# Decay-matrix path of the SSD step reworked: row broadcast loaded straight into a two-deep lm buffer, in-place min on VectorE, subtraction moved into the ScalarE Exp bias

A Trainium2 kernel in raw Bass, reviewed for correctness before it was run.

## The reference

~~~python
import numpy as np
import jax
import jax.numpy as jnp
def _softmax(x, axis=-1):
    return jax.nn.softmax(x, axis=axis)
def _gelu(x):
    return jax.nn.gelu(x, approximate=True)
def _silu(x):
    return jax.nn.silu(x)
def _sigmoid(x):
    return jax.nn.sigmoid(x)
def _layernorm(x, axis=-1, eps=1e-05):
    m = jnp.mean(x, axis=axis, keepdims=True)
    v = jnp.var(x, axis=axis, keepdims=True)
    return (x - m) / jnp.sqrt(v + eps)
def _scatter_add(tgt, idx, src, axis=0):
    return tgt.at[idx].add(src)
def _segment_sum(src, seg, n):
    return jax.ops.segment_sum(src, seg, n)
kernel_name = 'mk_recurrent_d1_jaxref_r8_1e2448'
def setup_inputs(seed: int=0):
    np.random.seed(seed)
    _w = jnp.asarray
    def _L0_attn_setup():
        import jax, jax.numpy as jnp
        import numpy as np
        H_SIZE = 512
        NH = 128
        HD = 64
        SS = 128
        K = 4
        NG = 8
        CHUNK = 128
        INTER = NH * HD
        CONV_DIM = INTER + 2 * NG * SS
        PROJ = INTER + CONV_DIM + NH
        DT_MIN, DT_MAX = (0.001, 100.0)
        EPS = 1e-05
        GROUP = INTER // NG
        def _ssd(x, Bm, Cm, D, dt, dt_bias):
            Bsz, S, H, P = x.shape
            N = Bm.shape[-1]
            A = -jnp.arange(1, H + 1, dtype=jnp.float32)
            dt = jnp.clip(jax.nn.softplus(dt + dt_bias), DT_MIN, DT_MAX)
            rep = H // Bm.shape[2]
            Bh = jnp.repeat(Bm, rep, axis=2)
            Ch = jnp.repeat(Cm, rep, axis=2)
            nc, L = (S // CHUNK, CHUNK)
            xc = x.reshape(Bsz, nc, L, H, P)
            dtc = dt.reshape(Bsz, nc, L, H)
            Bc = Bh.reshape(Bsz, nc, L, H, N)
            Cc = Ch.reshape(Bsz, nc, L, H, N)
            dA = jnp.swapaxes(dtc, 2, 3) * A[None, None, :, None]
            cs = jnp.cumsum(dA, axis=-1)
            seg = cs[..., :, None] - cs[..., None, :]
            tri = jnp.tril(jnp.ones((L, L), dtype=bool))
            Lmat = jnp.where(tri, jnp.exp(seg), 0.0)
            xdt = xc * dtc[..., None]
            scores = jnp.einsum('bclhn,bcshn->bchls', Cc, Bc) * Lmat
            Ydiag = jnp.einsum('bchls,bcshp->bclhp', scores, xdt)
            decay_states = jnp.exp(cs[..., -1:] - cs)
            states = jnp.einsum('bclhn,bchl,bclhp->bchpn', Bc, decay_states, xdt)
            chunk_decay = jnp.exp(cs[..., -1])
            def step(carry, inp):
                st, cd = inp
                new = carry * cd[:, :, None, None] + st
                return (new, carry)
            st_seq = jnp.moveaxis(states, 1, 0)
            cd_seq = jnp.moveaxis(chunk_decay, 1, 0)
            init = jnp.zeros_like(st_seq[0])
            _, prev = jax.lax.scan(step, init, (st_seq, cd_seq))
            prev = jnp.moveaxis(prev, 0, 1)
            Yoff = jnp.einsum('bclhn,bchpn,bchl->bclhp', Cc, prev, jnp.exp(cs))
            Y = (Ydiag + Yoff).reshape(Bsz, S, H, P) + x * D[None, None, :, None]
            return Y
        key = jax.random.key(seed)
        ks = jax.random.split(key, 5)
        s = 0.02
        return {'hidden_states': jax.random.normal(ks[0], (1, 256, H_SIZE), jnp.float32), 'in_proj_w': jax.random.normal(ks[1], (PROJ, H_SIZE), jnp.float32) * s, 'conv_w': jax.random.normal(ks[2], (CONV_DIM, 1, K), jnp.float32) * 0.1, 'conv_b': jnp.zeros((CONV_DIM,), jnp.float32), 'dt_bias': jnp.ones((NH,), jnp.float32), 'D': jnp.ones((NH,), jnp.float32), 'norm_w': jnp.ones((INTER,), jnp.float32), 'out_proj_w': jax.random.normal(ks[3], (H_SIZE, INTER), jnp.float32) * s}
    _L0_attn_in = _L0_attn_setup()
    def _L0_ffn_setup():
        import jax, jax.numpy as jnp
        import numpy as np
        GROUP = 64
        def dequant_q40(w, s, out_features, in_features):
            msb = w >> 4
            lsb = (w & 15 ^ 8) - 8
            g = jnp.concatenate([msb, lsb], axis=1).reshape(-1, GROUP)
            deq = g.astype(s.dtype) * s[:, None]
            return deq.reshape(out_features, in_features)
        key = jax.random.key(seed)
        ks = jax.random.split(key, 7)
        dim, hidden = (512, 1376)
        B, S = (2, 256)
        def packed(k, din, dout):
            return jax.random.randint(k, (din * dout // GROUP // 2, GROUP), -128, 128, dtype=jnp.int32)
        def scales(k, din, dout):
            return (jax.random.uniform(k, (din * dout // GROUP,), dtype=jnp.float32) + 0.5) * 0.01
        x = jax.random.normal(ks[0], (B, S, dim), dtype=jnp.float32)
        w1 = packed(ks[1], dim, hidden)
        s1 = scales(ks[2], dim, hidden)
        w2 = packed(ks[3], hidden, dim)
        s2 = scales(ks[4], hidden, dim)
        w3 = packed(ks[5], dim, hidden)
        s3 = scales(ks[6], dim, hidden)
        return {'x': x, 'w1': w1, 's1': s1, 'w2': w2, 's2': s2, 'w3': w3, 's3': s3}
    _L0_ffn_in = _L0_ffn_setup()
    _d = {'L0_attn_hidden_states': _L0_attn_in['hidden_states'], 'L0_attn_in_proj_w': _L0_attn_in['in_proj_w'], 'L0_attn_conv_w': _L0_attn_in['conv_w'], 'L0_attn_conv_b': _L0_attn_in['conv_b'], 'L0_attn_dt_bias': _L0_attn_in['dt_bias'], 'L0_attn_D': _L0_attn_in['D'], 'L0_attn_norm_w': _L0_attn_in['norm_w'], 'L0_attn_out_proj_w': _L0_attn_in['out_proj_w'], 'L0_ffn_w1': _L0_ffn_in['w1'], 'L0_ffn_s1': _L0_ffn_in['s1'], 'L0_ffn_w2': _L0_ffn_in['w2'], 'L0_ffn_s2': _L0_ffn_in['s2'], 'L0_ffn_w3': _L0_ffn_in['w3'], 'L0_ffn_s3': _L0_ffn_in['s3']}
    _x0 = _d['L0_attn_hidden_states']
    _d['L0_attn_hidden_states'] = jax.random.normal(jax.random.fold_in(jax.random.key(seed), 1), (2, 512, 512), dtype=_x0.dtype)
    del _x0
    return _d
def reference(L0_attn_hidden_states, L0_attn_in_proj_w, L0_attn_conv_w, L0_attn_conv_b, L0_attn_dt_bias, L0_attn_D, L0_attn_norm_w, L0_attn_out_proj_w, L0_ffn_w1, L0_ffn_s1, L0_ffn_w2, L0_ffn_s2, L0_ffn_w3, L0_ffn_s3):
    def _L0_attn_ref(hidden_states, in_proj_w, conv_w, conv_b, dt_bias, D, norm_w, out_proj_w):
        import jax, jax.numpy as jnp
        import numpy as np
        H_SIZE = 512
        NH = 128
        HD = 64
        SS = 128
        K = 4
        NG = 8
        CHUNK = 128
        INTER = NH * HD
        CONV_DIM = INTER + 2 * NG * SS
        PROJ = INTER + CONV_DIM + NH
        DT_MIN, DT_MAX = (0.001, 100.0)
        EPS = 1e-05
        GROUP = INTER // NG
        def _ssd(x, Bm, Cm, D, dt, dt_bias):
            Bsz, S, H, P = x.shape
            N = Bm.shape[-1]
            A = -jnp.arange(1, H + 1, dtype=jnp.float32)
            dt = jnp.clip(jax.nn.softplus(dt + dt_bias), DT_MIN, DT_MAX)
            rep = H // Bm.shape[2]
            Bh = jnp.repeat(Bm, rep, axis=2)
            Ch = jnp.repeat(Cm, rep, axis=2)
            nc, L = (S // CHUNK, CHUNK)
            xc = x.reshape(Bsz, nc, L, H, P)
            dtc = dt.reshape(Bsz, nc, L, H)
            Bc = Bh.reshape(Bsz, nc, L, H, N)
            Cc = Ch.reshape(Bsz, nc, L, H, N)
            dA = jnp.swapaxes(dtc, 2, 3) * A[None, None, :, None]
            cs = jnp.cumsum(dA, axis=-1)
            seg = cs[..., :, None] - cs[..., None, :]
            tri = jnp.tril(jnp.ones((L, L), dtype=bool))
            Lmat = jnp.where(tri, jnp.exp(seg), 0.0)
            xdt = xc * dtc[..., None]
            scores = jnp.einsum('bclhn,bcshn->bchls', Cc, Bc) * Lmat
            Ydiag = jnp.einsum('bchls,bcshp->bclhp', scores, xdt)
            decay_states = jnp.exp(cs[..., -1:] - cs)
            states = jnp.einsum('bclhn,bchl,bclhp->bchpn', Bc, decay_states, xdt)
            chunk_decay = jnp.exp(cs[..., -1])
            def step(carry, inp):
                st, cd = inp
                new = carry * cd[:, :, None, None] + st
                return (new, carry)
            st_seq = jnp.moveaxis(states, 1, 0)
            cd_seq = jnp.moveaxis(chunk_decay, 1, 0)
            init = jnp.zeros_like(st_seq[0])
            _, prev = jax.lax.scan(step, init, (st_seq, cd_seq))
            prev = jnp.moveaxis(prev, 0, 1)
            Yoff = jnp.einsum('bclhn,bchpn,bchl->bclhp', Cc, prev, jnp.exp(cs))
            Y = (Ydiag + Yoff).reshape(Bsz, S, H, P) + x * D[None, None, :, None]
            return Y
        Bsz, S, _ = hidden_states.shape
        proj = hidden_states @ in_proj_w.T
        gate, xBC, dt = jnp.split(proj, [INTER, INTER + CONV_DIM], axis=-1)
        xBC_t = jnp.swapaxes(xBC, 1, 2)
        conv = jax.lax.conv_general_dilated(xBC_t, conv_w, window_strides=(1,), padding=[(K - 1, 0)], feature_group_count=CONV_DIM)
        conv = conv + conv_b[None, :, None]
        xBC = jax.nn.silu(jnp.swapaxes(conv, 1, 2))
        x, Bm, Cm = jnp.split(xBC, [INTER, INTER + NG * SS], axis=-1)
        y = _ssd(x.reshape(Bsz, S, NH, HD), Bm.reshape(Bsz, S, NG, SS), Cm.reshape(Bsz, S, NG, SS), D, dt, dt_bias)
        y = y.reshape(Bsz, S, INTER)
        yg = y * jax.nn.silu(gate)
        yg_g = yg.reshape(Bsz, S, NG, GROUP)
        rstd = jax.lax.rsqrt(jnp.mean(jnp.square(yg_g), axis=-1, keepdims=True) + EPS)
        out = (yg_g * rstd).reshape(Bsz, S, INTER) * norm_w
        return out @ out_proj_w.T
    def _L0_ffn_ref(x, w1, s1, w2, s2, w3, s3):
        import jax, jax.numpy as jnp
        import numpy as np
        GROUP = 64
        def dequant_q40(w, s, out_features, in_features):
            msb = w >> 4
            lsb = (w & 15 ^ 8) - 8
            g = jnp.concatenate([msb, lsb], axis=1).reshape(-1, GROUP)
            deq = g.astype(s.dtype) * s[:, None]
            return deq.reshape(out_features, in_features)
        dim = x.shape[-1]
        hidden = w1.shape[0] * w1.shape[1] * 2 // dim
        W1 = dequant_q40(w1, s1, hidden, dim)
        W3 = dequant_q40(w3, s3, hidden, dim)
        W2 = dequant_q40(w2, s2, dim, hidden)
        a = jnp.einsum('bsd,hd->bsh', x, W1)
        b = jnp.einsum('bsd,hd->bsh', x, W3)
        h = jax.nn.silu(a) * b
        return jnp.einsum('bsh,dh->bsd', h, W2)
    x = L0_attn_hidden_states
    xn = _layernorm(x, axis=-1)
    s = _L0_attn_ref(xn, L0_attn_in_proj_w, L0_attn_conv_w, L0_attn_conv_b, L0_attn_dt_bias, L0_attn_D, L0_attn_norm_w, L0_attn_out_proj_w)
    g = _silu(_L0_ffn_ref(xn, L0_ffn_w1, L0_ffn_s1, L0_ffn_w2, L0_ffn_s2, L0_ffn_w3, L0_ffn_s3))
    x = x + s * g
    return x
_drawn_inputs = setup_inputs
def setup_inputs(seed=0):
    import zlib
    import numpy as np
    out = dict(_drawn_inputs(seed))
    spreads = {'L0_attn_conv_b': (0.0, 0.1),
     'L0_attn_dt_bias': (1.0, 0.2),
     'L0_attn_D': (1.0, 0.2),
     'L0_attn_norm_w': (1.0, 0.2)}
    factors = {}
    for name, (base, spread) in spreads.items():
        noise = np.random.default_rng([zlib.crc32(name.encode()), seed]).standard_normal(out[name].shape)
        drawn = base * np.exp(spread * noise) if base else spread * noise
        out[name] = jnp.asarray(drawn.astype(out[name].dtype))
    for name, factor in factors.items():
        out[name] = (out[name] * factor).astype(out[name].dtype)
    return out
~~~

## The kernel before

This version passed the check below.

Parts that the change does not touch are left out, as marked.

~~~python
from contextlib import ExitStack
import concourse.bass as bass
from concourse import mybir
ALU = mybir.AluOpType
ACT = mybir.ActivationFunctionType
F32 = mybir.dt.float32
R32 = mybir.dt.float32r
I32 = mybir.dt.int32
BF16 = mybir.dt.bfloat16
P = 128
SEQS, SEQ, DIM = 2, 512, 512
KT = DIM // P
HEADS, HD = 128, 64
GROUPS, CHUNK = 8, 128
INTER = HEADS * HD
GCH = INTER // GROUPS
HALF = GCH // 2
HH = HALF // HD
NC = SEQ // CHUNK
TT = SEQS * SEQ // P
CONVS = GCH // P + 2
STEPS = 2 * NC
BODIES = SEQS * GROUPS
JOBS = CONVS + 2
NQ = 6
Q_DT, Q_DEC, Q_DR, Q_ECS, Q_CS, Q_CD = range(NQ)
EPS = 1e-5
DT_MIN, DT_MAX = 0.001, 100.0
HIDDEN = 1376
MT = HIDDEN // P
MREST = HIDDEN - MT * P
X_POS = [0, 2, 4, 5, 6, 7, 8, 9]
B_POS, C_POS = 1, 3
X_JOB = [0, 2, 4, 5, 7, 9, 10, 11]
B_JOB, C_JOB, G_JOB, BT_JOB = 1, 3, 6, 8
class Body:
# ... lines 37 to 44 left out
    def is_number(self, n):
        return isinstance(self.n, int) and self.n == n
def at(body, s, d):
    s += d
    return body.plus(s // STEPS), s % STEPS
# ... lines 50 to 53 left out
FILL, DRAIN = Body(-1, 0, 0), Body(BODIES, 0, 0)
# ... lines 55 to 67 left out
def build(nc, x, w_conv, w_gate, w_out, w_dt, conv_p, norm_p, head_p, consts, w1q, w1s, w3q, w3s,
# ... lines 69 to 71 left out
    cs_d = nc.dram_tensor("cs_d", (TT, HEADS, CHUNK), F32).ap()
    hp_d = nc.dram_tensor("hp_d", (SEQS, 2 * GROUPS, P, NQ, NC, HH), F32).ap()
    mamba_d = nc.dram_tensor("mamba_d", (TT, P, DIM), F32).ap()
    with ExitStack() as ctx:
        def sem(name):
            return ctx.enter_context(nc.semaphore(name))
        def alloc(stack, name, shape, dt=F32):
            return stack.enter_context(nc.sbuf_tensor(name, [P] + shape, dt))
# ... lines 80 to 91 left out
        c_t = alloc(main, "c_t", [SEQ])
        cw_all = alloc(main, "cw_all", [GROUPS, CONVS, 5])
        nw_all = alloc(main, "nw_all", [GROUPS, 8])
        cw = alloc(main, "cw", [CONVS, 5])
        nw = alloc(main, "nw", [8])
        gate_hi = [alloc(main, f"gate_hi{h}", [KT, HALF], R32) for h in range(2)]
        gate_lo = [alloc(main, f"gate_lo{h}", [KT, HALF], R32) for h in range(2)]
        raw_o = alloc(main, "raw_o", [DIM])
        xt = alloc(main, "xt", [8, SEQ])
        gm = alloc(main, "gm", [NC, CHUNK])
        b_tok = alloc(main, "b_tok", [NC, P])
        gate2 = alloc(main, "gate2", [2, HALF])
        lm = alloc(main, "lm", [HH, CHUNK])
        cs_row = alloc(main, "cs_row", [HH, CHUNK])
        hp = [alloc(main, f"hp{h}", [NQ, NC, HH]) for h in range(2)]
        xdt = alloc(main, "xdt", [2, HALF])
        rstd_in = alloc(main, "rstd_in", [2, NC])
        rstd = alloc(main, "rstd", [NC])
        neg_half = alloc(main, "neg_half", [8])
        four_eps = alloc(main, "four_eps", [1])
        pre = ExitStack()
        x_in = alloc(pre, "x_in", [TT, DIM])
        stage = alloc(pre, "stage", [2 * GROUPS, NQ, NC, HH])
        wdt_raw = alloc(pre, "wdt_raw", [KT, P])
        wdt_hi = alloc(pre, "wdt_hi", [KT, P], R32)
        qt = [alloc(pre, f"qt{q}", [TT, CHUNK]) for q in range(NQ)]
# ... lines 118 to 155 left out
        bank = [ctx.enter_context(nc.psum_tensor(f"bank{i}", [P, 512], F32)) for i in range(8)]
# ... lines 157 to 212 left out
        rv_done = sem("rv_done")
        ty_done = sem("ty_done")
        yhi_done = sem("yhi_done")
        ylo_done = sem("ylo_done")
        o_done = sem("o_done")
        part0_done = sem("part0_done")
        part_done = sem("part_done")
        zero_done = sem("zero_done")
        acc_done = sem("acc_done")
        gate_done = sem("gate_done")
        tg_done = sem("tg_done")
        g2_done = sem("g2_done")
        seg_done = sem("seg_done")
        exp_done = sem("exp_done")
        sc_done = sem("sc_done")
        mamba_out = sem("mamba_out")
        q_in = [sem(f"q_in{i}") for i in range(3)]
        sh_in = sem("sh_in")
        nib_done = [sem(f"nib_done{i}") for i in range(3)]
        val_done = [sem(f"val_done{i}") for i in range(3)]
        fhi_done = [sem(f"fhi_done{i}") for i in range(3)]
        flo_done = [sem(f"flo_done{i}") for i in range(3)]
        up_done = sem("up_done")
        fs_done = sem("fs_done")
        fm_done = sem("fm_done")
# ... lines 238 to 246 left out
        N_CHAIN_ACT = 3 * SEQS + 1 + TT
# ... lines 248 to 251 left out
        def _(sp):
# ... lines 253 to 263 left out
                sp.dma_start(raw_c[:, pos % 2, :], w_conv[body.group, pos]).then_inc(rawc_in[pos % 2], 16)
            def load_gate(body, pos):
                wait(sp, wlo_g, 8 * body.n + pos)
                sp.dma_start(raw_g[:, :], w_gate[body.group, pos]).then_inc(rawg_in, 16)
            def load_out(body, pos):
                wait(sp, wlo_o, 8 * body.n + pos)
                sp.dma_start(raw_o[:, :], w_out[body.group, pos]).then_inc(rawo_in, 16)
            def load_hp(body, h):
                wait(sp, t_done, STEPS * (body.n - 1) + NC * h + NC)
                wait(sp, xd_done, STEPS * (body.n - 1) + NC * h + NC)
                sp.dma_start(hp[h][:, :, :, :], hp_d[body.seq, 2 * body.group + h]).then_inc(hp_in[h], 16)
            def load_row(body, s):
                wait(sp, seg_done, HH * (STEPS * body.n + s))
                sp.dma_start(cs_row[:, :, :],
                             cs_d[NC * body.seq + s % NC,
                                  bass.ds(2 * HH * body.group + HH * (s // NC), HH), :].partition_broadcast(P)
                             ).then_inc(row_in, 16)
            def step(body, s):
                for bd, pos in conv_pieces(*at(body, s, 1)) + late_pieces(*at(body, s, 1)):
                    if bd.exists() and not (bd.is_number(0) and pos < 2):
                        load_conv(bd, pos)
                bd, pos = gate_piece(*at(body, s, 1))
                if bd.exists() and not (bd.is_number(0) and pos == 0):
                    load_gate(bd, pos)
                bd, pos = out_piece(*at(body, s, 1))
                if bd.exists() and not (bd.is_number(0) and pos == 0):
# ... lines 290 to 356 left out
        def _(pe):
# ... lines 358 to 364 left out
            def step(body, s):
# ... lines 366 to 371 left out
                if pv.exists():
                    pe.wait_ge(yg_done, n)
                    wait(pe, xdt_done, n + 1 if body.exists() else n)
                    for k in range(4):
                        mm = pe.transpose(ps_t[:, k * P:(k + 1) * P], yt[:, (s - 1) % 2, k * P:(k + 1) * P],
                                          ident[:, :])
                    mm.then_inc(ty_done, 1)
                c, h = s % NC, s // NC
                if body.exists():
                    if body.is_number(0) and s == 0:
                        pe.wait_ge(qt_ev, NQ * SEQS)
                    wait(pe, t_done, n)
                    pe.wait_ge(xdt_done, n + 1)
                    pe.wait_ge(sc_done, n + 1)
                    for j in range(HH):
                        mm = pe.matmul(ps_ydiag[:, j * HD:(j + 1) * HD], lm[:, j, :],
                                       xdt[:, s % 2, j * HD:(j + 1) * HD], start=True, stop=True)
                    if c > 0:
                        if s == 1:
                            pe.wait_ge(clo_done, body.n + 1)
                        pe.wait_ge(slo_done, 6 * body.n + 3 * h + c)
                        l = slice(c * CHUNK, (c + 1) * CHUNK)
                        mm = split_mm(pe, ps_yoff[:, :], [(c_hi[:, l], c_lo[:, l], state_hi[:, :], state_lo[:, :])])
                    mm.then_inc(y_done, 1)
                bd, k = at(body, s, 5)
                if bd.exists() and k < 2:
                    project(bd, (B_POS, C_POS)[k], (B_JOB, C_JOB)[k], 2)
                if nx.exists() and s == 7:
                    wait(pe, a_free, JOBS * nx.n + BT_JOB - 1)
                    for cc in range(NC):
                        t = slice(cc * CHUNK, (cc + 1) * CHUNK)
                        mm = pe.transpose(ps_a[BT_JOB % 2][:, t], b_t[:, t], ident[:, :])
                    mm.then_inc(a_done, 1)
                bd, s1 = at(body, s, 1)
                if bd.exists():
# ... lines 407 to 409 left out
                    if bd.is_number(0) and s1 == 0:
                        pe.wait_ge(qt_ev, NQ * (SEQS - 1) + 1)
                    wait(pe, g2_done, n)
                    t = slice(bd.seq * SEQ + (s1 % NC) * P, bd.seq * SEQ + (s1 % NC + 1) * P)
# ... lines 414 to 433 left out
                if bd.exists():
                    if s1 % NC == 0:
                        pe.wait_ge(conv_done, CONVS * bd.n + X_POS[4 * (s1 // NC) + 3] + 1)
                    if bd.is_number(0) and s1 == 0:
                        pe.wait_ge(qt_ev, NQ * (SEQS - 1) + 2)
                    wait(pe, ylo_done, n)
                    for k in range(4):
                        mm = pe.transpose(ps_t[:, k * P:(k + 1) * P],
                                          xt[:, 4 * (s1 // NC) + k, (s1 % NC) * P:(s1 % NC + 1) * P], ident[:, :])
                    mm.then_inc(tx_done, 1)
                if nx.exists() and s == 6:
                    pe.wait_ge(conv_done, CONVS * nx.n + C_POS + 1)
                    wait(pe, a_free, JOBS * nx.n + G_JOB - 1)
                    for cc in range(NC):
                        t = slice(cc * CHUNK, (cc + 1) * CHUNK)
                        mm = pe.matmul(ps_a[G_JOB % 2][:, t], b_t[:, t], c_t[:, t], start=True, stop=True)
                    mm.then_inc(a_done, 1)
            pe.wait_ge(small_in, 16 * 5)
            for t in range(TT):
                pe.wait_ge(xn_done, t + 1)
                wait(pe, xnlo_done, t - 1)
                for k in range(KT):
                    mm = pe.transpose(ps_a[t % 2][:, k * P:(k + 1) * P], x_in[:, t, k * P:(k + 1) * P], ident[:, :])
                mm.then_inc(xnt_done, 1)
            pe.wait_ge(xnlo_done, TT)
            pe.wait_ge(xnhi_done, TT)
# ... lines 460 to 467 left out
            for b in range(SEQS):
# ... lines 469 to 471 left out
                for q in range(NQ):
                    i = NQ * b + q
                    wait(pe, qt_ev, i - NQ + 1)
                    for c in range(NC):
                        mm = pe.transpose(qt_bank[q][:, c * P:(c + 1) * P], qt[q][:, NC * b + c, :], ident[:, :])
                    mm.then_inc(qt_tr, 1)
            step(FILL, 7)
            def up(m, k, rows, b, i):
# ... lines 480 to 485 left out
                if i == 1:
                    mm.then_inc(up_done, 1)
            def ahead(s):
                if s == 5:
# ... lines 490 to 493 left out
                if s == 7:
                    pe.wait_ge(g2_done, STEPS * BODIES)
                    up(0, 0, P, 1, 0)
            over_bodies(pe, step, ahead)
# ... lines 498 to 505 left out
            for t in range(TT):
# ... lines 507 to 510 left out
                for m, r in enumerate(rows):
# ... lines 512 to 515 left out
                    for i, (a, b) in enumerate(((h_hi, w2_hi), (h_hi, w2_lo), (h_lo, w2_hi))):
                        mm = pe.matmul(bank[4 + t % 4][:, :], a[0:r, m, o], b[0:r, m, :],
                                       start=(m == 0 and i == 0), stop=(m == MT and i == 2))
                mm.then_inc(dn_done, 1)
        @block.scalar
        def _(act):
            def step(body, s):
                n = STEPS * body.n + s
                pp, s2 = at(body, s, -2)
                if pp.exists() and s2 < NC:
# ... lines 526 to 528 left out
                    wait(act, acc_done, NC * (pp.n - 1) + s2 + 1)
                    act.activation(part[:, s2, :], ps_o[:, :], ACT.Copy).then_inc(part0_done, 1)
                if s == 0 and body.exists():
                    act.wait_ge(conv_done, CONVS * body.n + C_POS + 1)
                    wait(act, y_done, n)
                    act.activation(c_hi[:, :], c_t[:, :], ACT.Copy).then_inc(chi_done, 1)
                weights(body, s)
                work(body, s)
            def conv_weights(pieces):
                for bd, pos in pieces:
                    if bd.exists():
# ... lines 540 to 542 left out
                        act.activation(conv_hi[w][:, :, :], raw_c[:, pos % 2, :].rearrange("p (k j) -> p k j", k=KT),
                                       ACT.Copy).then_inc(whi_c, 1)
            def weights(body, s):
                conv_weights(conv_pieces(body, s))
                bd, pos = gate_piece(body, s)
                if bd.exists():
                    act.wait_ge(rawg_in, 16 * (8 * bd.n + pos + 1))
                    wait(act, gate_done, STEPS * (bd.n - 1) + NC * (pos // 4) + NC)
                    act.activation(gate_hi[pos // 4][:, pos % 4, :], raw_g[:, :], ACT.Copy).then_inc(whi_g, 1)
                bd, pos = out_piece(body, s)
                if bd.exists():
# ... lines 554 to 559 left out
                    if pos == 0:
                        act.wait_ge(nw_done, bd.n + 1)
                    act.activation(raw_o[:, :], raw_o[:, :], ACT.Copy, scale=nw[:, pos:pos + 1]).then_inc(wn_o, 1)
                    act.wait_ge(wn_o, 8 * bd.n + pos + 1)
                    wait(act, o_done, STEPS * (bd.n - 1) + NC * (pos // 4) + NC)
                    act.activation(wout_hi[pos // 4][:, pos % 4, :], raw_o[:, :], ACT.Copy).then_inc(whi_o, 1)
            def last_tap(bd, pos, job):
                ci = CONVS * bd.n + pos
                if pos == 0:
                    act.wait_ge(cw_done, bd.n + 1)
                act.wait_ge(a_done, JOBS * bd.n + job + 1)
                wait(act, conv_done, ci - 1)
                act.activation(z[:, pos % 2, :], ps_a[job % 2][:, :], ACT.Identity, scale=cw[:, pos, 3:4],
                               bias=cw[:, pos, 4:5]).then_inc(tap0, 1)
            def sigmoid(bd, pos):
                ci = CONVS * bd.n + pos
                act.wait_ge(taps, 3 * (ci + 1))
                wait(act, conv_done, ci)
                act.activation(sig[:, :], z[:, pos % 2, :], ACT.Tanh).then_inc(th_done, 1)
                act.wait_ge(th_done, ci + 1)
                act.activation(sig[:, :], sig[:, :], ACT.Copy, bias=1.0).then_inc(sig_done, 1)
            def work(body, s):
                n = STEPS * body.n + s
                pv, ps = at(body, s, -1)
                if pv.exists() and ps % NC < NC - 1:
                    act.wait_ge(s_done, 6 * pv.n + 3 * (ps // NC) + ps % NC + 1)
                    wait(act, y_done, n)
                    act.activation(state_hi[:, :], state[:, :], ACT.Copy).then_inc(shi_done, 1)
                cb, k = at(body, s, 5)
                if cb.exists():
                    last_tap(cb, X_POS[k], X_JOB[k])
                if pv.exists():
                    act.wait_ge(ty_done, n)
                    wait(act, o_done, n - 1)
                    act.activation(y_hi[:, :, :], ps_t[:, :].rearrange("p (k j) -> p k j", k=4),
                                   ACT.Copy).then_inc(yhi_done, 1)
                if pv.exists():
                    act.wait_ge(yg_done, n)
                    wait(act, sq_done, n - 1)
                    wait(act, rv_done, 3 * (4 * pv.n + max(ps - NC, 0)))
                    act.activation(junk[:, :], yt[:, (s - 1) % 2, :], ACT.Square,
                                   scale=GCH ** -0.5,
                                   accum_out=rstd_in[:, ps // NC, ps % NC:ps % NC + 1]).then_inc(sq_done, 1)
                if cb.exists():
                    if k in (1, 2):
                        sigmoid(cb, (B_POS, C_POS)[k - 1])
                    sigmoid(cb, X_POS[k])
                if cb.exists() and k == 1:
                    last_tap(cb, C_POS, C_JOB)
                bd, s1 = at(body, s, 1)
                if bd.exists():
                    act.wait_ge(seg_done, HH * (n + 2))
                    act.activation(lm[:, :, :], lm[:, :, :], ACT.Exp).then_inc(exp_done, 1)
                    act.wait_ge(gate_done, n + 2)
                    wait(act, yg_done, n)
                    act.activation(gate2[:, s1 % 2, :], ps_g[:, :], ACT.Tanh, scale=0.5).then_inc(tg_done, 1)
                if cb.exists() and k == 0:
                    last_tap(cb, B_POS, B_JOB)
                if not body.is_number(-1):
                    conv_weights(late_pieces(body, s))
            for t in range(TT):
                act.wait_ge(xnt_done, t + 1)
                act.activation(xn_hi[:, :, t * P:(t + 1) * P],
                               ps_a[t % 2][:, :].rearrange("p (k j) -> p k j", k=KT), ACT.Copy).then_inc(xnhi_done, 1)
            act.wait_ge(wdt_in, 16)
            act.activation(wdt_hi[:, :, :], wdt_raw[:, :, :], ACT.Copy).then_inc(wdt_s, 1)
            weights(FILL, 2)
            weights(FILL, 3)
            half = [slice(NC * b, NC * (b + 1)) for b in range(SEQS)]
            for b in range(SEQS):
                act.wait_ge(dtp_done, b + 1)
                act.activation(qt[Q_DEC][:, half[b], :].rearrange("p c l -> p (c l)"), (ps_s, ps_o)[b][:, :],
                               ACT.Abs, bias=heads[:, 0:1]).then_inc(pa, 1)
            for b in range(SEQS):
                act.wait_ge(pa, b + 1)
                act.activation(qt[Q_DR][:, half[b], :], qt[Q_DEC][:, half[b], :], ACT.Exp, scale=-1.0).then_inc(pa, 1)
            for b in range(SEQS):
                act.wait_ge(pa, SEQS + b + 1)
                act.activation(qt[Q_ECS][:, half[b], :], qt[Q_DR][:, half[b], :], ACT.Ln, bias=1.0).then_inc(pa, 1)
            conv_weights(late_pieces(FILL, 3))
            weights(FILL, 4)
            work(FILL, 3)
            act.wait_ge(pd, 4 * SEQS + TT)
            act.dma_start(cs_d.rearrange("t h l -> h t l"), qt[Q_CS][:, :, :]).then_inc(cs_out, 16)
            act.activation(qt[Q_ECS][:, :, :], qt[Q_CS][:, :, :], ACT.Exp).then_inc(pa, 1)
            for c in range(TT):
                act.activation(qt[Q_DEC][:, c, :], qt[Q_CS][:, c, :], ACT.Exp, bias=qt[Q_CS][:, c, CHUNK - 1:CHUNK],
                               scale=-1.0).then_inc(pa, 1)
            weights(FILL, 5)
            work(FILL, 4)
            for b in range(SEQS):
                if b:
                    for s in (5, 6):
                        weights(FILL, s + 1)
                        work(FILL, s)
                    act.wait_ge(hp_out, 16 * b)
                for q in range(NQ):
                    i = NQ * b + q
                    act.wait_ge(qt_tr, i + 1)
                    act.activation(stage[:, :, q, :, :].rearrange("p u c h -> p c u h"),
                                   qt_bank[q][:, :].rearrange("p (c u h) -> p c u h", c=NC, h=HH),
                                   ACT.Copy).then_inc(qt_ev, 1)
                act.wait_ge(qt_ev, NQ * (b + 1))
                act.dma_start(hp_d[b].rearrange("u p q c h -> p u (q c h)"),
                              stage[:, :, :, :, :].rearrange("p u q c h -> p u (q c h)")).then_inc(hp_out, 16)
            work(FILL, 7)
            def unpack(m, k, rows, parts):
                for i in parts:
                    act.wait_ge(val_done[i], m + 1)
                    if i < 2:
                        wait(act, up_done, 2 * m - 2)
                        act.activation(up_hi[i][k][:, :, 0:rows],
                                       q_s[i][:, :].rearrange("p (k j) -> p k j", k=KT)[:, :, 0:rows],
                                       ACT.Copy).then_inc(fhi_done[i], 1)
                    else:
                        act.activation(w2_hi[0:rows, m, :], q_s[i][0:rows, :], ACT.Copy).then_inc(fhi_done[i], 1)
            def ahead(s):
                if s == 3:
# ... lines 678 to 686 left out
            def hidden(m, k, rows):
# ... lines 688 to 691 left out
                for b in range(SEQS):
                    act.wait_ge(fm_done, 2 * m + b + 1)
                    act.activation(h_hi[0:rows, m, b * SEQ:(b + 1) * SEQ], fh[0:rows, b, :],
                                   ACT.Copy).then_inc(hhi_done, 1)
            staggered(act, unpack, hidden)
            for t in range(TT):
# ... lines 698 to 703 left out
        def _(dve):
            def step(body, s):
# ... lines 706 to 713 left out
                    dve.tensor_copy(cw[:, :, :], cw_all[:, nx.group, :, :]).then_inc(cw_done, 1)
                if s == (3 if nx.is_number(0) else 5) and nx.exists():
                    wait(dve, wn_o, 8 * nx.n)
                    dve.tensor_copy(nw[:, :], nw_all[:, nx.group, :]).then_inc(nw_done, 1)
                if body.exists():
                    dve.wait_ge(tx_done, n + 1)
                    if c == 0:
                        dve.wait_ge(hp_in[h], 16 * (body.n + 1))
                    wait(dve, y_done, n - 1)
                    wait(dve, xd_done, n - 1)
                    dve.tensor_tensor(by_head(xdt[:, s % 2, :]), by_head(ps_t[:, :]), column(hp[h], Q_DT, c),
                                      ALU.mult).then_inc(xdt_done, 1)
                pv, ps = at(body, s, -1)
                pc, ph = ps % NC, ps // NC
                if pv.exists() and pc < NC - 1:
                    si = 6 * pv.n + 3 * ph + pc
                    dve.wait_ge(st_done, si + 1)
                    wait(dve, slo_done, si)
                    wait(dve, shi_done, si)
                    if pc == 0:
                        wait(dve, sd_done, 4 * pv.n + 2 * ph)
                        dve.tensor_copy(state[:, :], ps_s[:, :]).then_inc(s_done, 1)
                    else:
                        dve.wait_ge(sd_done, 4 * pv.n + 2 * ph + pc)
                        dve.tensor_tensor(state[:, :], ps_s[:, :], state[:, :], ALU.add).then_inc(s_done, 1)
# ... lines 739 to 770 left out
                if pv.exists() and pc < NC - 1:
                    dve.wait_ge(shi_done, si + 1)
                    wait(dve, y_done, n)
                    dve.tensor_tensor(state_lo[:, :], state[:, :], state_hi[:, :].bitcast(F32),
                                      ALU.subtract).then_inc(slo_done, 1)
                if cb.exists():
                    conv(cb, X_POS[k], X_JOB[k])
                if pv.exists():
                    dve.wait_ge(yhi_done, n)
                    wait(dve, o_done, n - 1)
                    dve.tensor_tensor(y_lo[:, :, :], ps_t[:, :].rearrange("p (k j) -> p k j", k=4),
                                      y_hi[:, :, :].bitcast(F32), ALU.subtract).then_inc(ylo_done, 1)
                if body.exists():
                    dve.wait_ge(y_done, n + 1)
                    wait(dve, ty_done, n - 1)
                    wait(dve, sq_done, n - 1)
                    if c == 0:
                        dve.tensor_copy(yt[:, s % 2, :], ps_ydiag[:, :]).then_inc(t_done, 1)
                    else:
                        t0 = 6 * body.n + 3 * h + c
                        dve.tensor_tensor(by_head(yt[:, s % 2, :]), by_head(ps_yoff[:, :]),
                                          column(hp[h], Q_ECS, c), ALU.mult).then_inc(t0_done, 1)
                        dve.wait_ge(t0_done, t0)
                        dve.tensor_tensor(yt[:, s % 2, :], ps_ydiag[:, :], yt[:, s % 2, :], ALU.add
                                          ).then_inc(t_done, 1)
                bd, s1 = at(body, s, 1)
                if bd.exists():
                    c1, h1 = s1 % NC, s1 // NC
                    if c1 == 0:
                        dve.wait_ge(hp_in[h1], 16 * (bd.n + 1))
                    dve.wait_ge(row_in, 16 * (n + 2))
                    wait(dve, y_done, n + 1)
                    for j in range(HH):
                        dve.tensor_scalar(lm[:, j, :], cs_row[:, j, :], hp[h1][:, Q_CS, c1, j:j + 1], 0.0,
                                          ALU.subtract, ALU.min).then_inc(seg_done, 1)
                    if s in (4, 5) and isinstance(body.n, int) and body.n % GROUPS == 0:
                        if body.n:
                            dve.wait_ge(mamba_out, 16)
                        else:
                            dve.wait_ge(hp_out, 16 * SEQS)
                        dve.memset(acc[:, 2 * s - 8:2 * s - 6, :], 0.0).then_inc(zero_done, 1)
                if pp.exists() and s2 >= NC:
                    dve.wait_ge(part_done, NC * pp.n + c2 + 1)
                    dve.wait_ge(rv_done, 3 * (NC * pp.n + c2 + 1))
                    dve.wait_ge(zero_done, 2 * (pp.seq + 1))
                    wait(dve, acc_done, NC * pp.n + c2)
                    dve.scalar_tensor_tensor(acc[:, c2, :], part[:, c2, :], rstd[:, c2:c2 + 1],
                                             acc[:, c2, :], ALU.mult, ALU.add).then_inc(acc_done, 1)
                if cb.exists() and k == 1:
                    conv(cb, C_POS, C_JOB)
                if bd.exists():
                    dve.wait_ge(exp_done, n + 2)
                    if s1 == 0:
                        dve.wait_ge(a_free, JOBS * bd.n + G_JOB + 1)
                    dve.tensor_tensor(lm[:, :, :], lm[:, :, :], gm[:, c1, :].unsqueeze(1).broadcast_to((P, HH, CHUNK)),
                                      ALU.mult).then_inc(sc_done, 1)
                    dve.wait_ge(tg_done, n + 2)
                    dve.scalar_tensor_tensor(gate2[:, s1 % 2, :], gate2[:, s1 % 2, :], 1.0, ps_g[:, :], ALU.add,
                                             ALU.mult).then_inc(g2_done, 1)
            for b in range(SEQS):
                for t in range(NC * b, NC * b + NC):
                    dve.wait_ge(x_in_s[t], 16)
                    dve.bn_stats(bn[:, t, :], x_in[:, t, :]).then_inc(bn_done, 1)
                for t in range(NC * b, NC * b + NC):
                    dve.wait_ge(bn_done, NC * b + t + 1)
                    dve.bn_aggr(mv[:, t, :], bn[:, t, :]).then_inc(bn_done, 1)
            for b in range(SEQS):
                dve.wait_ge(lnr_done, 2 * b + 2)
                for t in range(NC * b, NC * b + NC):
                    dve.tensor_scalar(x_in[:, t, :], x_in[:, t, :], mv[:, t, 0:1], ln_r[:, t:t + 1], ALU.subtract,
                                      ALU.mult).then_inc(xn_done, 1)
            dve.wait_ge(small_in, 16 * 5)
            dve.tensor_scalar(cw_all[:, :, :, :], cw_all[:, :, :, :], 0.5, None, ALU.mult).then_inc(cw_half, 1)
            dve.memset(ones[:, :], 1.0).then_inc(pd, 1)
            for t in range(TT):
                dve.wait_ge(xnhi_done, t + 1)
                o = slice(t * P, (t + 1) * P)
                dve.tensor_tensor(xn_lo[:, :, o], ps_a[t % 2][:, :].rearrange("p (k j) -> p k j", k=KT),
                                  xn_hi[:, :, o].bitcast(F32), ALU.subtract).then_inc(xnlo_done, 1)
            dve.wait_ge(wdt_s, 1)
            dve.tensor_tensor(wdt_lo[:, :, :], wdt_raw[:, :, :], wdt_hi[:, :, :].bitcast(F32),
                              ALU.subtract).then_inc(wdtlo_s, 1)
            step(FILL, 2)
            n_pd = 1
# ... lines 855 to 866 left out
            for b in range(SEQS):
                dve.wait_ge(pd, 2 + SEQS + b)
                dve.tensor_scalar(qt[Q_DT][:, half[b], :], qt[Q_DT][:, half[b], :], DT_MIN, DT_MAX, ALU.max,
                                  ALU.min).then_inc(pd, 1)
            n_pd += SEQS
            dve.wait_ge(pd, n_pd)
            dve.tensor_scalar(qt[Q_CD][:, :, :], qt[Q_DT][:, :, :], heads[:, 2:3], None, ALU.mult).then_inc(pd, 1)
            n_pd += 1
            dve.wait_ge(pd, n_pd)
# ... lines 876 to 881 left out
            for b in range(SEQS):
# ... lines 883 to 886 left out
                dve.tensor_scalar(qt[Q_DR][:, half[b], :], qt[Q_DR][:, half[b], :], heads[:, 1:2], None,
                                  ALU.mult).then_inc(pd, 1)
                dve.wait_ge(pa, 3 * SEQS + 1)
                dve.tensor_copy(qt[Q_CD][:, half[b], :],
                                qt[Q_ECS][:, half[b], CHUNK - 1:CHUNK].broadcast_to((P, NC, CHUNK))).then_inc(pd, 1)
                n_pd += 2
                if b == 0:
# ... lines 894 to 896 left out
            def unpack(m, k, rows, parts):
# ... lines 898 to 912 left out
                for i in parts:
                    cols = ([t[:, :].rearrange("p (k j) -> p k j", k=KT)[:, :, 0:rows] for t in (q_raw[i], q_s[i])]
                            if i < 2 else [q_raw[i][0:rows, :], q_s[i][0:rows, :]])
                    dve.wait_ge(nib_done[i], 2 * m + 2)
                    dve.tensor_tensor(cols[1], cols[0], cols[1], ALU.mult).then_inc(val_done[i], 1)
            def ahead(s):
                if s in (3, 4):
# ... lines 920 to 924 left out
            def hidden(m, k, rows):
                for b in range(SEQS):
                    dve.wait_ge(fs_done, 2 * m + b + 1)
                    wait(dve, hlo_done, 2 * m + b - 1)
                    dve.tensor_tensor(fh[0:rows, b, :], bank[4 * k + 2 * b + 1][0:rows, :], fa[0:rows, b, :],
                                      ALU.mult).then_inc(fm_done, 1)
            staggered(dve, unpack, hidden)
            for t in range(TT):
                dve.wait_ge(g_done, t + 1)
                dve.wait_ge(s_in[t % 2], 32 * (t // 2 + 1))
                dve.tensor_tensor(fh[:, t % 2, :], fh[:, t % 2, :], fa[:, t % 2, :], ALU.mult).then_inc(r1_done, 1)
        @block.gpsimd
        def _(pool):
# ... lines 938 to 947 left out
            def conv_weights(pieces):
                for bd, pos in pieces:
                    if bd.exists():
# ... lines 951 to 954 left out
                        pool.tensor_tensor(conv_lo[w][:, :, :],
                                           raw_c[:, pos % 2, :].rearrange("p (k j) -> p k j", k=KT),
                                           conv_hi[w][:, :, :].bitcast(F32), ALU.subtract).then_inc(wlo_c, 1)
            def weights(body, s):
                conv_weights(conv_pieces(body, s))
                bd, pos = gate_piece(body, s)
                if bd.exists():
                    pool.wait_ge(whi_g, 8 * bd.n + pos + 1)
                    pool.tensor_tensor(gate_lo[pos // 4][:, pos % 4, :], raw_g[:, :],
                                       gate_hi[pos // 4][:, pos % 4, :].bitcast(F32), ALU.subtract).then_inc(wlo_g, 1)
                bd, pos = out_piece(body, s)
                if bd.exists():
                    pool.wait_ge(whi_o, 8 * bd.n + pos + 1)
                    pool.tensor_tensor(wout_lo[pos // 4][:, pos % 4, :], raw_o[:, :],
                                       wout_hi[pos // 4][:, pos % 4, :].bitcast(F32), ALU.subtract).then_inc(wlo_o, 1)
            def step(body, s):
                n = STEPS * body.n + s
                c, h = s % NC, s // NC
                if body.exists():
                    pool.wait_ge(xdt_done, n + 1)
                    wait(pool, st_done, 6 * body.n + 3 * h + c)
                    if c == 0:
                        pool.wait_ge(hp_in[h], 16 * (body.n + 1))
                    pool.tensor_tensor(by_head(xw[:, :]), by_head(xdt[:, s % 2, :]), column(hp[h], Q_DEC, c),
                                       ALU.mult).then_inc(xw_done, 1)
                    wait(pool, tadd_done, n)
                    pool.tensor_tensor(by_head(xd[:, :]), by_head(xdt[:, s % 2, :]), column(hp[h], Q_DR, c),
                                       ALU.mult).then_inc(xd_done, 1)
                    if c in (1, 2):
                        pool.wait_ge(slo_done, 6 * body.n + 3 * h + c)
                        pool.tensor_tensor(by_head(state[:, :]), by_head(state[:, :]), column(hp[h], Q_CD, c),
                                           ALU.mult).then_inc(sd_done, 1)
                weights(body, s)
                work(body, s)
            def work(body, s):
                n = STEPS * body.n + s
                def silu(bd, pos, dst):
                    pool.wait_ge(sig_done, CONVS * bd.n + pos + 1)
                    pool.tensor_tensor(dst, z[:, pos % 2, :], sig[:, :], ALU.mult).then_inc(conv_done, 1)
                cb, k = at(body, s, 5)
                if cb.exists() and k in (1, 2):
# ... lines 996 to 1000 left out
                if cb.exists():
                    wait(pool, tx_done, STEPS * (cb.n - 1) + NC * (k // 4) + NC)
                    silu(cb, X_POS[k], xt[:, k, :])
                if body.exists():
# ... lines 1005 to 1063 left out
N_CHAIN_DVE = 4 * SEQS + TT + 3
# ... lines 1065 to 1100 left out
UP, DOWN = (0, 1), (2,)
# ... lines 1102 to 1113 left out
def kernel(**inputs):
# ... lines 1115 to 1157 left out
    for name, v in ins.items():
        arrays[name + "_dram"] = v = keep(v)
        args[name] = nc.dram_tensor(name + "_dram", v.shape, mybir.dt.from_np(v.dtype), kind="ExternalInput").ap()
    args["out"] = nc.dram_tensor("out_dram", (SEQS, SEQ, DIM), F32, kind="ExternalOutput").ap()
# ... lines 1162 to 1164 left out
~~~

## The change

The change drops the separate `cs_row` buffer. The cumulative-sum row is broadcast by DMA directly into one of two `lm` tiles, so a row can be fetched while the other tile is still feeding the matmuls. Eight VectorE `tensor_scalar` instructions per step become one `scalar_tensor_tensor` that takes the min of row and column in place. ScalarE subtracts the column through its per-head `bias`, which is possible because `hp` now stores the cumulative sum negated. The min and Exp are moved earlier in the step to shorten the chain to `sc_done`.

~~~diff
--- before.py
+++ after.py
@@ -100,10 +100,9 @@
         xt = alloc(main, "xt", [8, SEQ])
         gm = alloc(main, "gm", [NC, CHUNK])
         b_tok = alloc(main, "b_tok", [NC, P])
         gate2 = alloc(main, "gate2", [2, HALF])
-        lm = alloc(main, "lm", [HH, CHUNK])
-        cs_row = alloc(main, "cs_row", [HH, CHUNK])
+        lm = [alloc(main, f"lm{i}", [HH, CHUNK]) for i in range(2)]
         hp = [alloc(main, f"hp{h}", [NQ, NC, HH]) for h in range(2)]
         xdt = alloc(main, "xdt", [2, HALF])
         rstd_in = alloc(main, "rstd_in", [2, NC])
         rstd = alloc(main, "rstd", [NC])
@@ -221,9 +220,9 @@
         acc_done = sem("acc_done")
         gate_done = sem("gate_done")
         tg_done = sem("tg_done")
         g2_done = sem("g2_done")
-        seg_done = sem("seg_done")
+        min_done = sem("min_done")
         exp_done = sem("exp_done")
         sc_done = sem("sc_done")
         mamba_out = sem("mamba_out")
         q_in = [sem(f"q_in{i}") for i in range(3)]
@@ -272,10 +271,10 @@
                 wait(sp, t_done, STEPS * (body.n - 1) + NC * h + NC)
                 wait(sp, xd_done, STEPS * (body.n - 1) + NC * h + NC)
                 sp.dma_start(hp[h][:, :, :, :], hp_d[body.seq, 2 * body.group + h]).then_inc(hp_in[h], 16)
             def load_row(body, s):
-                wait(sp, seg_done, HH * (STEPS * body.n + s))
-                sp.dma_start(cs_row[:, :, :],
+                wait(sp, y_done, STEPS * body.n + s - 1)
+                sp.dma_start(lm[s % 2][:, :, :],
                              cs_d[NC * body.seq + s % NC,
                                   bass.ds(2 * HH * body.group + HH * (s // NC), HH), :].partition_broadcast(P)
                              ).then_inc(row_in, 16)
             def step(body, s):
@@ -383,9 +382,9 @@
                     wait(pe, t_done, n)
                     pe.wait_ge(xdt_done, n + 1)
                     pe.wait_ge(sc_done, n + 1)
                     for j in range(HH):
-                        mm = pe.matmul(ps_ydiag[:, j * HD:(j + 1) * HD], lm[:, j, :],
+                        mm = pe.matmul(ps_ydiag[:, j * HD:(j + 1) * HD], lm[s % 2][:, j, :],
                                        xdt[:, s % 2, j * HD:(j + 1) * HD], start=True, stop=True)
                     if c > 0:
                         if s == 1:
                             pe.wait_ge(clo_done, body.n + 1)
@@ -577,8 +576,19 @@
                 wait(act, conv_done, ci)
                 act.activation(sig[:, :], z[:, pos % 2, :], ACT.Tanh).then_inc(th_done, 1)
                 act.wait_ge(th_done, ci + 1)
                 act.activation(sig[:, :], sig[:, :], ACT.Copy, bias=1.0).then_inc(sig_done, 1)
+            def decay(body, s):
+                bd, s1 = at(body, s, 1)
+                if bd.exists():
+                    n, c1, h1 = STEPS * body.n + s, s1 % NC, s1 // NC
+                    if c1 == 0:
+                        act.wait_ge(hp_in[h1], 16 * (bd.n + 1))
+                    act.wait_ge(min_done, n + 2)
+                    for j in range(HH):
+                        e = act.activation(lm[s1 % 2][:, j, :], lm[s1 % 2][:, j, :], ACT.Exp,
+                                           bias=hp[h1][:, Q_CS, c1, j:j + 1])
+                    e.then_inc(exp_done, 1)
             def work(body, s):
                 n = STEPS * body.n + s
                 pv, ps = at(body, s, -1)
                 if pv.exists() and ps % NC < NC - 1:
@@ -599,18 +609,17 @@
                     wait(act, rv_done, 3 * (4 * pv.n + max(ps - NC, 0)))
                     act.activation(junk[:, :], yt[:, (s - 1) % 2, :], ACT.Square,
                                    scale=GCH ** -0.5,
                                    accum_out=rstd_in[:, ps // NC, ps % NC:ps % NC + 1]).then_inc(sq_done, 1)
+                decay(body, s)
                 if cb.exists():
                     if k in (1, 2):
                         sigmoid(cb, (B_POS, C_POS)[k - 1])
                     sigmoid(cb, X_POS[k])
                 if cb.exists() and k == 1:
                     last_tap(cb, C_POS, C_JOB)
                 bd, s1 = at(body, s, 1)
                 if bd.exists():
-                    act.wait_ge(seg_done, HH * (n + 2))
-                    act.activation(lm[:, :, :], lm[:, :, :], ACT.Exp).then_inc(exp_done, 1)
                     act.wait_ge(gate_done, n + 2)
                     wait(act, yg_done, n)
                     act.activation(gate2[:, s1 % 2, :], ps_g[:, :], ACT.Tanh, scale=0.5).then_inc(tg_done, 1)
                 if cb.exists() and k == 0:
@@ -657,9 +666,9 @@
                     i = NQ * b + q
                     act.wait_ge(qt_tr, i + 1)
                     act.activation(stage[:, :, q, :, :].rearrange("p u c h -> p c u h"),
                                    qt_bank[q][:, :].rearrange("p (c u h) -> p c u h", c=NC, h=HH),
-                                   ACT.Copy).then_inc(qt_ev, 1)
+                                   ACT.Copy, scale=-1.0 if q == Q_CS else 1.0).then_inc(qt_ev, 1)
                 act.wait_ge(qt_ev, NQ * (b + 1))
                 act.dma_start(hp_d[b].rearrange("u p q c h -> p u (q c h)"),
                               stage[:, :, :, :, :].rearrange("p u q c h -> p u (q c h)")).then_inc(hp_out, 16)
             work(FILL, 7)
@@ -722,8 +731,17 @@
                     wait(dve, y_done, n - 1)
                     wait(dve, xd_done, n - 1)
                     dve.tensor_tensor(by_head(xdt[:, s % 2, :]), by_head(ps_t[:, :]), column(hp[h], Q_DT, c),
                                       ALU.mult).then_inc(xdt_done, 1)
+                bd, s1 = at(body, s, 1)
+                if bd.exists():
+                    c1, h1 = s1 % NC, s1 // NC
+                    if c1 == 0:
+                        dve.wait_ge(hp_in[h1], 16 * (bd.n + 1))
+                    dve.wait_ge(row_in, 16 * (n + 2))
+                    dve.scalar_tensor_tensor(lm[s1 % 2][:, :, :],
+                                             hp[h1][:, Q_CS, c1, :].unsqueeze(2).broadcast_to((P, HH, CHUNK)), -1.0,
+                                             lm[s1 % 2][:, :, :], ALU.mult, ALU.min).then_inc(min_done, 1)
                 pv, ps = at(body, s, -1)
                 pc, ph = ps % NC, ps // NC
                 if pv.exists() and pc < NC - 1:
                     si = 6 * pv.n + 3 * ph + pc
@@ -794,16 +812,9 @@
                         dve.tensor_tensor(yt[:, s % 2, :], ps_ydiag[:, :], yt[:, s % 2, :], ALU.add
                                           ).then_inc(t_done, 1)
                 bd, s1 = at(body, s, 1)
                 if bd.exists():
-                    c1, h1 = s1 % NC, s1 // NC
-                    if c1 == 0:
-                        dve.wait_ge(hp_in[h1], 16 * (bd.n + 1))
-                    dve.wait_ge(row_in, 16 * (n + 2))
-                    wait(dve, y_done, n + 1)
-                    for j in range(HH):
-                        dve.tensor_scalar(lm[:, j, :], cs_row[:, j, :], hp[h1][:, Q_CS, c1, j:j + 1], 0.0,
-                                          ALU.subtract, ALU.min).then_inc(seg_done, 1)
+                    c1 = s1 % NC
                     if s in (4, 5) and isinstance(body.n, int) and body.n % GROUPS == 0:
                         if body.n:
                             dve.wait_ge(mamba_out, 16)
                         else:
@@ -821,9 +832,10 @@
                 if bd.exists():
                     dve.wait_ge(exp_done, n + 2)
                     if s1 == 0:
                         dve.wait_ge(a_free, JOBS * bd.n + G_JOB + 1)
-                    dve.tensor_tensor(lm[:, :, :], lm[:, :, :], gm[:, c1, :].unsqueeze(1).broadcast_to((P, HH, CHUNK)),
+                    dve.tensor_tensor(lm[s1 % 2][:, :, :], lm[s1 % 2][:, :, :],
+                                      gm[:, c1, :].unsqueeze(1).broadcast_to((P, HH, CHUNK)),
                                       ALU.mult).then_inc(sc_done, 1)
                     dve.wait_ge(tg_done, n + 2)
                     dve.scalar_tensor_tensor(gate2[:, s1 % 2, :], gate2[:, s1 % 2, :], 1.0, ps_g[:, :], ALU.add,
                                              ALU.mult).then_inc(g2_done, 1)
~~~

## The check

The check is the build for the chip, then a run in the instruction-level simulator with its race detector on. The run must end, and the outputs must be finite and agree with the reference within bounds. The ways it can end:

A. it passes
B. a data race: two accesses to the same memory (SBUF, PSUM or DRAM) that nothing orders, a PSUM bank conflict among them
C. a semaphore race: a wait that different increments can meet, or an increment or clear that is not ordered with a wait and can change what the wait sees
D. deadlock or hang: instructions wait on each other for ever, whether the build finds the cycle, the simulator stops, or the run times out
E. NaN or inf turns up in an output or on the way
F. wrong values: finite, but they differ from the reference by more than the check allows
G. a read of memory that was never written or still holds another tile's data, or an access out of bounds
H. the build refuses the kernel: no space, an operand or instruction that the hardware rules do not allow, or a check of the builder such as low-precision accumulation
I. the chip stops the program with an error

## The review, before the run

Let r be the global row index. Row r is min-ed in VectorE step n = r-1 and used by PE in step r.

**Algebra and numerics.** `stage` now holds -cs for `Q_CS` only. The VectorE op forms (-cs_s)·(-1) min cs_l, and Exp adds the bias -cs_s. The result is exp(min(cs_l - cs_s, 0)), as before. The negations are exact and the affine rounds once. The visible readers of `hp` use `Q_DT`, `Q_ECS`, `Q_DEC`, `Q_DR` and `Q_CD`, so the sign flip stays local. Safe.

**Shapes and space.** Two `lm` tiles of [HH, CHUNK] replace `lm` plus `cs_row`, so the size is equal. The broadcast operand is [P, 8, 128] and the immediate form is already used for `gate2`. Safe.

**`lm` reuse.** `wait(sp, y_done, STEPS * body.n + s - 1)` is y_done >= r-1, so PE step r-2 is over. That step follows `sc_done`, Exp, min and the DMA of row r-2 in the same tile. STEPS is even, so `s % 2` alternates across bodies. Safe.

**`hp` reuse with the new ScalarE reader.** `load_hp` waits `t_done` of the half's last step. That follows `y_done`, `sc_done` and `exp_done`, so the bias reads are finished. Safe.

**Counts.** `min_done` and `exp_done` each rise once per row, and both are awaited at n+2. FILL step 7 has n = -1 and waits for 1. Only the last of the eight Exps increments. This relies on in-order completion, as the Pool `xw` read of `hp` before `xd_done` already does. Probably safe.

**`row_in`.** This deserves the least trust. It is still one semaphore, and VectorE waits `dve.wait_ge(row_in, 16 * (n + 2))`. Formerly `load_row` waited `seg_done >= HH * r`. Row r-1 had then been consumed, so its DMA had landed, and only one row DMA was ever in flight. The new wait proves only that row r-2 is finished. Whether row r-1 has landed must come from somewhere else:

- When step r-2 has c > 0, PE waits `slo_done`. VectorE produces that after the min of row r-1 in the same step, so row r-1 has landed. Ordered.
- When step r-2 has c = 0 (s = 0 or 4), PE needs `xdt_done`, which VectorE issues before the min of row r-1. It also needs `sc_done`, `t_done` and `yg_done` from earlier steps. Nothing there implies `row_in >= 16 * r`, so row r may be issued while row r-1 is in flight.
- At the start, row 0 waits y_done >= -1 and row 1 waits y_done >= 0, so neither wait holds anything back.

With rows 0 and 1 both outstanding, 32 increments are on the way, and row 0's wait for 16 can be met by a mixture, unless another wait already shows that row 0 has landed. The Trainium skill's DMA page says a transfer's 16 increments come from engines that finish independently. It asks for one semaphore per in-flight slot, because two transfers sharing one can satisfy the earlier wait too soon. Other buffers of the kernel follow this: `rawc_in[pos % 2]` for two `raw_c` slots, `hp_in[h]`, `x_in_s[t]`, `s_in[t % 2]`. Here the buffer became two-deep and the semaphore did not.

**Deadlock.** The call site of `load_row` is not shown. If SP issues row n+2 in its step n, the order closes, since PE step n needs nothing from that load. If it issues row n+1 in step n, after `load_gate`, there is a cycle at c = 1 or 2. `load_gate` waits `wlo_g`, Pool's piece waits `slo_done`, VectorE's slo now follows the min, and the min waits for the row. Fetching a step ahead of use matches the weight loads, so this is the less likely reading. An unseen SP wait could also order the rows.

A 24%, B 6%, C 51%, D 13%, E 1%, F 2%, G 1%, H 2%, I 0%.

Forecast: C

## The result

The version failed with a semaphore race.

~~~text
SemaphoreRace: SP (I-113) increments semaphore 132:row_in from 32 to 48 and is not ordered after DVE (I-8556)'s wait for it >= 32, which can be met by SP (I-104) (incremented it to 32) and also by this update: on hardware the wait may pass after either.
~~~

## The repair

A later version passed the same check. Against the failing version:

~~~diff
--- before.py
+++ after.py
@@ -172,19 +172,19 @@
         qt_tr = sem("qt_tr")
         qt_ev = sem("qt_ev")
         cs_out = sem("cs_out")
         hp_out = sem("hp_out")
         init_p = sem("init_p")
         rawc_in = [sem(f"rawc_in{i}") for i in range(2)]
         rawg_in = sem("rawg_in")
         rawo_in = sem("rawo_in")
         hp_in = [sem(f"hp_in{i}") for i in range(2)]
-        row_in = sem("row_in")
+        row_in = [sem(f"row_in{i}") for i in range(2)]
         whi_c, whi_g, whi_o = sem("whi_c"), sem("whi_g"), sem("whi_o")
         wn_o = sem("wn_o")
         wlo_c, wlo_g, wlo_o = sem("wlo_c"), sem("wlo_g"), sem("wlo_o")
         a_done = sem("a_done")
         a_free = sem("a_free")
         cw_half = sem("cw_half")
         cw_done, nw_done = sem("cw_done"), sem("nw_done")
         tap0 = sem("tap0")
         taps = sem("taps")
@@ -270,19 +270,19 @@
             def load_hp(body, h):
                 wait(sp, t_done, STEPS * (body.n - 1) + NC * h + NC)
                 wait(sp, xd_done, STEPS * (body.n - 1) + NC * h + NC)
                 sp.dma_start(hp[h][:, :, :, :], hp_d[body.seq, 2 * body.group + h]).then_inc(hp_in[h], 16)
             def load_row(body, s):
                 wait(sp, y_done, STEPS * body.n + s - 1)
                 sp.dma_start(lm[s % 2][:, :, :],
                              cs_d[NC * body.seq + s % NC,
                                   bass.ds(2 * HH * body.group + HH * (s // NC), HH), :].partition_broadcast(P)
-                             ).then_inc(row_in, 16)
+                             ).then_inc(row_in[s % 2], 16)
             def step(body, s):
                 for bd, pos in conv_pieces(*at(body, s, 1)) + late_pieces(*at(body, s, 1)):
                     if bd.exists() and not (bd.is_number(0) and pos < 2):
                         load_conv(bd, pos)
                 bd, pos = gate_piece(*at(body, s, 1))
                 if bd.exists() and not (bd.is_number(0) and pos == 0):
                     load_gate(bd, pos)
                 bd, pos = out_piece(*at(body, s, 1))
                 if bd.exists() and not (bd.is_number(0) and pos == 0):
@@ -731,19 +731,19 @@
                     wait(dve, y_done, n - 1)
                     wait(dve, xd_done, n - 1)
                     dve.tensor_tensor(by_head(xdt[:, s % 2, :]), by_head(ps_t[:, :]), column(hp[h], Q_DT, c),
                                       ALU.mult).then_inc(xdt_done, 1)
                 bd, s1 = at(body, s, 1)
                 if bd.exists():
                     c1, h1 = s1 % NC, s1 // NC
                     if c1 == 0:
                         dve.wait_ge(hp_in[h1], 16 * (bd.n + 1))
-                    dve.wait_ge(row_in, 16 * (n + 2))
+                    dve.wait_ge(row_in[s1 % 2], 16 * (STEPS // 2 * bd.n + s1 // 2 + 1))
                     dve.scalar_tensor_tensor(lm[s1 % 2][:, :, :],
                                              hp[h1][:, Q_CS, c1, :].unsqueeze(2).broadcast_to((P, HH, CHUNK)), -1.0,
                                              lm[s1 % 2][:, :, :], ALU.mult, ALU.min).then_inc(min_done, 1)
                 pv, ps = at(body, s, -1)
                 pc, ph = ps % NC, ps // NC
                 if pv.exists() and pc < NC - 1:
                     si = 6 * pv.n + 3 * ph + pc
                     dve.wait_ge(st_done, si + 1)
                     wait(dve, slo_done, si)
~~~

## Why

**The lines.** `load_row` issues each row's DMA with `.then_inc(row_in, 16)` after `wait(sp, y_done, STEPS * body.n + s - 1)`. VectorE waits `dve.wait_ge(row_in, 16 * (n + 2))` before the in-place min. The `lm` buffer became two deep while `row_in` stayed a single counter.

**The counts.** Each row adds 16, so row r takes `row_in` from 16r to 16(r+1). A wait for 32 means 16(n + 2) = 32, so n = 0. That is VectorE in step 0 of body 0, waiting for row 1. The increment from 16 to 32 is row 1's DMA, and the one from 32 to 48 is row 2's.

**The order that is missing.** Row 2 waits for `y_done` >= 0 + 2 - 1 = 1, which means PE has finished the step 0 matmuls that raise `y_done`.

- In step 0, c = 0, so PE skips the `if c > 0` branch and its `slo_done` wait.
- Its visible waits in that block are `xdt_done` >= 1, `sc_done` >= 1 and, at the start, `qt_ev`.
- VectorE increments `sc_done` for row 0 in the FILL step with n = -1.
- In step 0 VectorE increments `xdt_done` first and reaches the `row_in` wait for 32 afterwards.

PE can therefore finish those matmuls, and SP can issue row 2, while VectorE has not yet passed its wait for row 1. Row 2's increment can then help to meet that wait, which is what the message says.

By the printed waits, the same gap recurs wherever step r-2 has c = 0, that is s = 0 or 4. At c > 0, PE waits for `slo_done` >= 6·body.n + 3h + c. VectorE produces that count later in the same step than the min of row r-1, so those rows are ordered.

**Why the earlier version passed.** Its `load_row` waited `seg_done` >= HH·r. All eight subtractions of row r-1 had then run, and they follow VectorE's wait for that row. Only one row DMA could be outstanding.

**The repair.** All of its changed lines serve this fault: two semaphores, the increment on `row_in[s % 2]`, and the wait on `row_in[s1 % 2]` for `16 * (STEPS // 2 * bd.n + s1 // 2 + 1)`. Each parity gets four rows per body, so the count is right.

The next increment on the semaphore of row r comes from row r+2, which waits `y_done` >= r+1. PE step r needs `sc_done` >= r+1. That follows `exp_done`, then `min_done`, then VectorE's wait for row r. For row 1, the next user of `row_in[1]` is row 3, held by `y_done` >= 2. The old wait that protects the `lm` tile now also protects its semaphore.

This is a cure and not a silencing. At most one DMA is in flight per semaphore, and two rows can still overlap.

**Not settled.** The call sites of `load_row` are not printed, so it is open whether rows 0 and 1 could also overlap at the start. The message names only the wait for 32. An extra SP wait on `min_done` >= r with a single semaphore should also order the increments, at the cost of the overlap (not run).

## On a chip

It could do harm: the Trainium skill's "DMA: Bandwidth & Descriptors" page says a DMA's 16 increments come from engines that finish independently, and that in one test program on trn2 two DMAs in flight on one semaphore let a wait pass while some partitions were still stale. Here VectorE could run the min on parts of `lm[1]` that row 1 has not filled, and the late bytes could overwrite the result. This rests on that page and the code; no run on a chip is shown, and it needs row 1 to lag until PE has finished the step 0 matmuls that raise `y_done`.

## The review in hindsight

The forecast was right. The deciding step was the split by c: "PE needs `xdt_done`, which VectorE issues before the min of row r-1", so "Nothing there implies `row_in >= 16 * r`". With r = 2 this is the reported pair.

The worked numbers used a pair that the message does not name, the start: "With rows 0 and 1 both outstanding, 32 increments are on the way, and row 0's wait for 16 can be met by a mixture." Which SP waits stand between those two loads lies in lines left out; the review allowed for this with "An unseen SP wait could also order the rows." The message names the wait for 32 and the increment to 48. Putting r = 2 into the c = 0 bullet gives exactly that from printed lines: `y_done` >= 1 against VectorE's wait at n = 0.

The deadlock suspicion was fairly held open. The repaired version passed without a change to the place where `load_row` is called.

## What to carry to other kernels

When a DMA target goes from one buffer to two, give the completion semaphore the same depth, because, when two DMAs in flight share a counter, the later one's increments can help to meet the wait for the earlier one. For every wait on a counter that DMAs increment, find the next increment of that counter beyond those the wait counts and prove that it is issued only after the wait has passed, or only after the counted increments have landed. A buffer-free signal from an earlier trip does not prove this by itself. Check the trips that skip a branch, since here the ordering through `slo_done` existed only for c > 0.
